# A change to a kernel

A Trainium2 kernel in raw Bass. Each change is traced through the code before it is run; then its result is given, and at the end why.

## The inputs

From the reference program:

~~~python
kernel_name = 'mk_flamingo_gated_d2_seqx_r8_f4d450'
~~~

The reference program's inputs, by name, type and shape:

~~~text
x: float32 [8, 56, 256]
ctx_2048: float32 [8, 1500, 256]
mask_1xSxS2_ff0: float32 [1, 56, 1500]
mask_BxS2_ik0: int32 [8, 1500]
g_xattn: float32 [2]
g_ffn: float32 [2]
L0_xattn_Wq: float32 [256, 2048]
L0_xattn_bq: float32 [2048]
L0_xattn_Wk: float32 [256, 512]
L0_xattn_bk: float32 [512]
L0_xattn_Wv: float32 [256, 512]
L0_xattn_bv: float32 [512]
L0_xattn_Wo: float32 [2048, 256]
L0_xattn_qn_w: float32 [128]
L0_xattn_kn_w: float32 [128]
L0_ffn_w_gate: float32 [1024, 256]
L0_ffn_w_up: float32 [1024, 256]
L0_ffn_w_down: float32 [256, 1024]
L1_xattn_Wq: float32 [256, 256]
L1_xattn_bq: float32 [256]
L1_xattn_Wk: float32 [256, 256]
L1_xattn_bk: float32 [256]
L1_xattn_Wv: float32 [256, 256]
L1_xattn_bv: float32 [256]
L1_xattn_Wo: float32 [256, 256]
L1_xattn_bo: float32 [256]
L1_xattn_ln_gamma: float32 [256]
L1_xattn_ln_beta: float32 [256]
L1_xattn_residual_scale: float32 []
L1_ffn_sw1: float32 [2, 256, 176]
L1_ffn_sb1: float32 [2, 176]
L1_ffn_sw2: float32 [2, 176, 256]
L1_ffn_sb2: float32 [2, 256]
L1_ffn_rw1: float32 [32, 256, 176]
L1_ffn_rb1: float32 [32, 176]
L1_ffn_rw2: float32 [32, 176, 256]
L1_ffn_rb2: float32 [32, 256]
L1_ffn_router_w: float32 [256, 32]
L1_ffn_router_b: float32 [32]
~~~

## The kernel

This version passes the check below. Parts that the changes do not touch are left out, as marked.

~~~python
import math
from contextlib import ExitStack
import concourse.bass as bass
from concourse import mybir
ALU = mybir.AluOpType
ACT = mybir.ActivationFunctionType
AX = mybir.AxisListType
F32 = mybir.dt.float32
F32R = mybir.dt.float32r
BF16 = mybir.dt.bfloat16
I32 = mybir.dt.int32
B, S, H = 8, 56, 256
# ... lines 13 to 17 left out
NT = T // TT
# ... lines 19 to 23 left out
NH, NKV, HD = 16, 4, 128
QG = NH // NKV * S
# ... lines 26 to 42 left out
    def link(self, ins):
        ins.then_inc(self.sem, 1)
        self.n += 1
        self.eng.wait_ge(self.sem, self.base + self.n)
def query_phase(nc, sem, keep, nxt, x_in, wq_in, bq_in, qw_in, kw_in, ident_in, q_scratch):
    with ExitStack() as ctx:
        sb = lambda name, shape, dt=F32: ctx.enter_context(nc.sbuf_tensor(name, shape, dt))
        x, ident, mhalf = keep["x"], keep["ident"], keep["mhalf"]
        wq = sb("wq", [P, KC, NH * HD])
        bq = sb("bq", [TT, NH * HD])
# ... lines 53 to 55 left out
        stats = sb("qa_stats", [TT, NT, 6])
        mv = sb("qa_mv", [TT, NT, 2])
        var = sb("qa_var", [TT, NT])
        rstd = sb("qa_rstd", [TT, NT])
        xn = sb("qa_xn", [TT, NT, H])
        xnT = sb("qa_xnT", [P, KC, T])
        q = sb("qa_q", [TT, NT, NH * HD])
        sq = sb("qa_sq", [TT, 2, 512])
        ssq = sb("qa_ssq", [TT, NT, NH])
        qvar = sb("qa_qvar", [TT, NT, NH])
        qr = sb("qa_qr", [TT, NT, NH])
        qT = sb("qa_qT", [P, 2, 2, NH, S])
# ... lines 68 to 70 left out
        dve_chain, var_ready, rstd_ready, xn_ready, xt_done, xt_copied = (sem(n) for n in (
# ... lines 72 to 93 left out
        def _(pool):
            pool.memset(mhalf[:, :], -0.5).then_inc(mhalf_set, 1)
            pool.wait_ge(mhalf_set, 1)
            pool.wait_ge(var_ready, 1)
            pool.tensor_tensor(rstd[:, :], var[:, :], mhalf[:TT, 0:NT], ALU.pow).then_inc(rstd_ready, 1)
            for t in range(NT):
                pool.wait_ge(qvar_ready, t + 1)
                pool.tensor_tensor(qr[:, t, :], qvar[:, t, :], mhalf[:TT, 0:NH], ALU.pow).then_inc(qr_ready, 1)
# ... lines 102 to 120 left out
        def _(pe):
            pe.wait_ge(loaded_id, 16)
            for t in range(NT):
                pe.wait_ge(xn_ready, t + 1)
                wait_for(pe, xt_copied, t - 1)
                for c in range(KC):
                    mm = pe.transpose(ps[t % 2][:, c * TT:(c + 1) * TT], xn[:, t, c * P:(c + 1) * P],
# ... lines 128 to 153 left out
        def _(dve):
            ch = Chain(dve, dve_chain)
            dve.wait_ge(loaded_x, 16)
            for t in range(NT):
                last = dve.bn_stats(stats[:, t, :], x[:, t, :])
            ch.link(last)
            for t in range(NT):
                last = dve.bn_aggr(mv[:, t, :], stats[:, t, :])
            ch.link(last)
            dve.tensor_scalar(var[:, :], mv[:, :, 1], 1e-5, None, ALU.add).then_inc(var_ready, 1)
            dve.wait_ge(rstd_ready, 1)
            for t in range(NT):
                dve.tensor_scalar(xn[:, t, :], x[:, t, :], mv[:, t, 0:1], rstd[:, t:t + 1],
                                  ALU.subtract, ALU.mult).then_inc(xn_ready, 1)
# ... lines 168 to 205 left out
def attention0_inputs(sem, sb, place, place_w, ctx_in, mask_in, wk_in, bk_in, wv_in, bv_in):
# ... lines 207 to 234 left out
    def split_low(dve):
# ... lines 236 to 238 left out
        for pc in range(2):
            cols = slice(pc * PW, (pc + 1) * PW)
# ... lines 241 to 245 left out
def attention0_phase(nc, sem, keep, pre, load_next, load_weights, ctx_in, q_scratch, o_scratch):
    with ExitStack() as ctx:
# ... lines 248 to 271 left out
        q_raw = sb("b_q", [P, NH * S])
        q_hi = [sb(f"b_q_hi{i}", [P, NH * S], F32R) for i in range(2)]
        q_lo = [sb(f"b_q_lo{i}", [P, NH * S], F32R) for i in range(2)]
        oT = sb("b_oT", [P, NH, 2, S])
# ... lines 276 to 531 left out
        def _(dve):
            def split(b, pc, par):
                dve.wait_ge(ctx_hi, b * PIECES + pc + 1)
                cols = slice(pc * PW, (pc + 1) * PW)
# ... lines 536 to 557 left out
            def keys_low(unit, i):
                b, g, _ = unit
                dve.wait_ge(kt_hi_ready, (b * NKV + g) * QUADS + i + 1)
                cols = slice(i * QW, (i + 1) * QW)
# ... lines 562 to 582 left out
            def outputs(u, g, par, pair):
# ... lines 584 to 586 left out
                dve.tensor_scalar(oT[:, g * NH // NKV:(g + 1) * NH // NKV, par, :],
# ... lines 588 to 639 left out
def layer_norm(dve, ch, x, stats, mv, var, var_ready, rstd_ready, rstd, out, out_ready, base, tiles=range(NT)):
    ts = slice(tiles[0], tiles[-1] + 1)
    for t in tiles:
        last = dve.bn_stats(stats[:, t, :], x[:, t, :])
    ch.link(last)
    for t in tiles:
        last = dve.bn_aggr(mv[:, t, :], stats[:, t, :])
    ch.link(last)
    dve.tensor_scalar(var[:, ts], mv[:, ts, 1], 1e-5, None, ALU.add).then_inc(var_ready, 1)
    dve.wait_ge(rstd_ready, base + 1)
    for t in tiles:
        dve.tensor_scalar(out[:, t, :], x[:, t, :], mv[:, t, 0:1], rstd[:, t:t + 1],
                          ALU.subtract, ALU.mult).then_inc(out_ready, 1)
def ffn0_phase(nc, sem, keep, wo_loaded, o_first_loaded, o_stored, w_loaded, nxt, o_scratch, gates_in, identb_in, had_in, wq1_in, bq1_in):
    with ExitStack() as ctx:
        sb = lambda name, shape, dt=F32: ctx.enter_context(nc.sbuf_tensor(name, shape, dt))
        x, ident, mhalf, gate = keep["x"], keep["ident"], keep["mhalf"], keep["gate"]
        q1T = keep["q1T"]
        oT = [keep["o_first"]] + [sb(f"c_oT{t}", [P, NH, TT]) for t in range(1, NT)]
        wo = keep["wo"]
        w_raw = keep["w_raw"]
        w3 = sb("c_w_ternary", [P, 3, 2048], BF16)
        wabs = sb("c_w_abs", [P, 4])
        wmean = sb("c_w_mean", [P, 4])
        wscale = sb("c_w_scale", [P, 4])
        ones = sb("c_ones", [P, P])
        gate_raw = sb("c_gate_raw", [P, 4])
        identb = sb("c_identb", [P, P], BF16)
        identf = sb("c_had", [P, P])
        stats = sb("c_stats", [TT, NT, 6])
        mv = sb("c_mv", [TT, NT, 2])
        var = sb("c_var", [TT, NT])
        rstd = sb("c_rstd", [TT, NT])
        xn = sb("c_xn", [TT, NT, H])
        amax = sb("c_amax", [TT, 2, NT])
        arec = sb("c_arec", [TT, 2, NT])
        ascale = sb("c_ascale", [TT, 2, NT])
        deq = sb("c_deq", [TT, 3, NT])
        xq = sb("c_xq", [TT, NT, H], BF16)
        xqT = sb("c_xqT", [P, NT, KC, TT], BF16)
        sg = sb("c_silu", [TT, NT, 2, 512])
        inter = sb("c_inter", [TT, NT, F0])
        iT = sb("c_interT", [P, NT, FC0, TT])
        u = [sb(f"c_had{i}", [TT, NT, FC0, P]) for i in range(1)]
        xq_t = u[0][:, :, 0:KC, :].rearrange("p t c d -> p t (c d)")
        zq = sb("c_zq", [TT, NT, F0], BF16)
        zT = sb("c_zT", [P, NT, FC0, TT], BF16)
        xnT = sb("c_xnT", [P, KC, T])
        wq1 = sb("c_wq1", [P, KC, H])
        bq1 = sb("c_bq1", [P, KC])
        ps = [ctx.enter_context(nc.psum_tensor(f"c_ps{i}", [P, 512], F32)) for i in range(8)]
        o_loaded = [o_first_loaded] + [sem(f"c_o_loaded{t}") for t in range(1, NT)]
        (c_loaded, gates_loaded) = (sem(n) for n in (
            "c_others_loaded", "c_gates_loaded"))
        (chain, gate_ready, wabs_ready, wsum_done, w_ready, wo_done) = (sem(n) for n in (
            "c_chain", "c_gate_ready", "c_wabs_ready", "c_wsum_done", "c_w_ready", "c_wo_done"))
        had_summed = sem("c_had_summed")
        (var_ready, rstd_ready, xn_ready, xq_ready, xqt_done, xqt_copied, gu_done, silu_done, inter_ready) = (
            sem(n) for n in ("c_var_ready", "c_rstd_ready", "c_xn_ready", "c_xq_ready", "c_xqT_done", "c_xqT_copied",
                             "c_gate_up_done", "c_silu_done", "c_inter_ready"))
        (it_done, it_copied, had_done, had_copied, zq_ready, zt_done, zt_copied, down_done, xnt_done, xnt_copied,
         q1_done, q1_copied) = (sem(n) for n in (
            "c_interT_done", "c_interT_copied", "c_had_done", "c_had_copied", "c_zq_ready", "c_zT_done",
            "c_zT_copied", "c_down_done", "c_xnT_done", "c_xnT_copied", "c_q1_done", "c_q1_copied"))
        block = ctx.enter_context(nc.Block())
        @block.sync
        def _(sp):
            for t in range(NT):
                if t > 0:
                    sp.wait_ge(o_stored, 16 * (t + 2))
                    sp.dma_start(oT[t][:, :, :], o_scratch[t].rearrange("p (h s) -> p h s", h=NH)).then_inc(o_loaded[t], 16)
                if t == 0:
                    sp.dma_start(gate_raw[:, :], gates_in.partition_broadcast(P)).then_inc(gates_loaded, 16)
            sp.dma_start(identb[:, :], identb_in).then_inc(c_loaded, 16)
            sp.dma_start(identf[:, :], had_in).then_inc(c_loaded, 16)
            sp.dma_start(wq1[:, :, :], wq1_in.rearrange("(c p) n -> p c n", p=P)).then_inc(c_loaded, 16)
            sp.dma_start(bq1[:, :], bq1_in).then_inc(c_loaded, 16)
            sp.wait_ge(wo_done, 1)
            nxt["load"](sp)
        def butterflies(eng, ch, t):
            eng.wait_ge(had_copied, 2 * t + 2)
            a, b = u[0][:, t], inter[:, t, :].rearrange("p (c d) -> p c d", d=P)
            for w in (4, 2, 1):
                av, bv_ = (v.rearrange("p (g two w) d -> p g two (w d)", two=2, w=w) for v in (a, b))
                eng.tensor_tensor(bv_[:, :, 0], av[:, :, 0], av[:, :, 1], ALU.add)
                ch.link(eng.tensor_tensor(bv_[:, :, 1], av[:, :, 0], av[:, :, 1], ALU.subtract))
# ... lines 726 to 736 stand in the diff
            act.wait_ge(gates_loaded, 16)
            act.activation(gate[:, :], gate_raw[:, :], ACT.Tanh).then_inc(gate_ready, 1)
            act.wait_ge(w_loaded, 48)
            for k in range(3):
                act.activation(w3[:, k, :], w_raw[:, k, :], ACT.Abs,
                               accum_out=wabs[:, k:k + 1]).then_inc(wabs_ready, 1)
            def tokens_to_columns(tiles):
                for t in tiles:
# ... lines 745 to 754 stand in the diff
                                   scale=deq[:, 0, t:t + 1]).then_inc(silu_done, 1)
            for t in range(NT):
                for n in range(2):
                    act.wait_ge(it_done, 2 * t + n + 1)
                    act.copy(iT[:, t, 4 * n:4 * n + 4, :],
                             ps[2 * t + n][:, 0:4 * TT].rearrange("p (c s) -> p c s", c=4)).then_inc(it_copied, 1)
            for t in range(NT):
                for n in range(2):
                    act.wait_ge(had_done, 2 * t + n + 1)
                    act.mul(u[0][:, t, 4 * n:4 * n + 4, :].rearrange("p c d -> p (c d)"), ps[2 * t + n][:TT, :],
                            float(F0) ** -0.5).then_inc(had_copied, 1)
            for t in range(NT):
                act.wait_ge(zt_done, t + 1)
                act.copy(zT[:, t, :, :], ps[2 * t].bitcast(BF16)[:, 0:FC0 * TT].rearrange("p (c s) -> p c s", c=FC0)
                         ).then_inc(zt_copied, 1)
            act.wait_ge(wo_done, NT)
            nxt["split_high"](act)
            for t in range(NT):
                act.wait_ge(xnt_done, t + 1)
                act.copy(xnT[:, :, t * TT:(t + 1) * TT], ps[2 * t][:, 0:KC * TT].rearrange("p (c s) -> p c s", c=KC)
                         ).then_inc(xnt_copied, 1)
        @block.tensor
        def _(pe):
            pe.wait_ge(wo_loaded, 16)
# ... lines 779 to 785 stand in the diff
                                   start=h == 0, stop=h == NH - 1)
                mm.then_inc(wo_done, 1)
            pe.wait_ge(c_loaded, 64)
            def tokens_to_columns(tiles):
                for t in tiles:
                    pe.wait_ge(xq_ready, t + 1)
                    for c in range(KC):
# ... lines 793 to 803 stand in the diff
                    else:
                        pe.wait_ge(inter_ready, t + 1)
                    for k in range(2):
                        for c in range(KC):
                            mm = pe.matmul(ps[2 * t + k][:TT, :], xqT[:, t, c, :],
                                           w3[:, k, c * F0 + n * 512:c * F0 + (n + 1) * 512],
                                           start=c == 0, stop=c == KC - 1)
                    mm.then_inc(gu_done, 1)
            for t in range(NT):
                pe.wait_ge(inter_ready, NT + t + 1)
                for n in range(2):
                    for j in range(4):
                        c = 4 * n + j
                        mm = pe.transpose(ps[2 * t + n][:, j * TT:(j + 1) * TT], inter[:, t, c * P:(c + 1) * P],
                                          ident[:TT, :TT])
                    mm.then_inc(it_done, 1)
            for t in range(NT):
                pe.wait_ge(it_copied, 2 * t + 2)
                for n in range(2):
                    for j in range(4):
                        mm = pe.matmul(ps[2 * t + n][:TT, j * P:(j + 1) * P], iT[:, t, 4 * n + j, :], identf[:, :],
                                       start=True, stop=True)
                    mm.then_inc(had_done, 1)
            pe.wait_ge(w_ready, 3)
            for t in range(NT):
                pe.wait_ge(zq_ready, t + 1)
                for c in range(FC0):
                    mm = pe.transpose(ps[2 * t].bitcast(BF16)[:, c * TT:(c + 1) * TT], zq[:, t, c * P:(c + 1) * P],
                                      identb[:TT, :TT])
                mm.then_inc(zt_done, 1)
                pe.wait_ge(zt_copied, t + 1)
                for c in range(FC0):
                    mm = pe.matmul(ps[2 * t + 1][:TT, 0:H], zT[:, t, c, :], w3[:, 2, c * H:(c + 1) * H],
                                   start=c == 0, stop=c == FC0 - 1)
                mm.then_inc(down_done, 1)
            for t in range(NT):
                pe.wait_ge(xn_ready, NT + t + 1)
                for c in range(KC):
                    mm = pe.transpose(ps[2 * t][:, c * TT:(c + 1) * TT], xn[:, t, c * P:(c + 1) * P], ident[:TT, :TT])
                mm.then_inc(xnt_done, 1)
            pe.wait_ge(xnt_copied, NT)
            for o in range(KC):
                for c in range(KC):
                    mm = pe.matmul(ps[2 * o][:, 0:T], wq1[:, c, o * P:(o + 1) * P], xnT[:, c, :],
                                   start=c == 0, stop=c == KC - 1)
                mm.then_inc(q1_done, 1)
        @block.vector
        def _(dve):
            ch = Chain(dve, chain)
            def ternary(k):
                ch.link(dve.tensor_scalar(w_raw[:, k, :], w_raw[:, k, :], wscale[:, k:k + 1], BIG, ALU.mult, ALU.add))
                ch.link(dve.tensor_scalar(w_raw[:, k, :], w_raw[:, k, :], BIG, 1.0, ALU.subtract, ALU.min))
                dve.tensor_scalar(w3[:, k, :], w_raw[:, k, :], -1.0, None, ALU.max).then_inc(w_ready, 1)
            dve.memset(ones[:, :], 1.0).then_inc(wabs_ready, 1)
            dve.wait_ge(gate_ready, 1)
            def scales(n, src, tiles):
                ts = slice(tiles[0], tiles[-1] + 1)
                for t in tiles:
                    last = dve.tensor_reduce(amax[:, n, t:t + 1], src(t), AX.X, ALU.max, apply_absolute_value=True)
                ch.link(last)
                ch.link(dve.tensor_scalar(amax[:, n, ts], amax[:, n, ts], 1e-5, None, ALU.max))
                ch.link(dve.reciprocal(arec[:, n, ts], amax[:, n, ts]))
                ch.link(dve.tensor_scalar(ascale[:, n, ts], arec[:, n, ts], 128.0, None, ALU.mult))
            def residual(t):
                dve.wait_ge(wo_done, t + 1)
                return dve.scalar_tensor_tensor(out=x[:, t, :], in0=ps[2 * t][:TT, 0:H], scalar=gate[:TT, 0:1],
                                                in1=x[:, t, :], op0=ALU.mult, op1=ALU.add)
            def unscale(tiles):
                ts = slice(tiles[0], tiles[-1] + 1)
                for k in range(2):
                    last = dve.tensor_scalar(deq[:, k, ts], amax[:, 0, ts], 1.0 / 128, wmean[:TT, k:k + 1],
                                             ALU.mult, ALU.mult)
                return last
            def quantised(n, tiles):
# ... lines 878 to 905 stand in the diff
                    dve.scalar_tensor_tensor(out=inter[:, t, n * 512:(n + 1) * 512], in0=ps[2 * t + 1][:TT, :],
                                             scalar=deq[:, 1, t:t + 1], in1=sg[:, t, n, :],
                                             op0=ALU.mult, op1=ALU.mult).then_inc(inter_ready, 1)
            ternary(2)
            ch.link(dve.tensor_scalar(wmean[:, 3:4], wmean[:, 2:3], gate[:, 2:3], 1.0 / 128, ALU.mult, ALU.mult))
            for t in range(NT):
                if t < NT - 1:
                    butterflies(dve, ch, t)
                else:
                    dve.wait_ge(had_summed, 3)
                scales(1, lambda t: inter[:, t, :], range(t, t + 1))
                dve.tensor_scalar(deq[:, 2, t:t + 1], amax[:, 1, t:t + 1], wmean[:TT, 3:4], None, ALU.mult)
                ch.link(dve.tensor_scalar(u[0][:, t].rearrange("p c d -> p (c d)"), inter[:, t, :],
                                          ascale[:, 1, t:t + 1], BIG, ALU.mult, ALU.add))
                dve.tensor_scalar(zq[:, t, :], u[0][:, t].rearrange("p c d -> p (c d)"), BIG, 127.0,
                                  ALU.subtract, ALU.min).then_inc(zq_ready, 1)
            for t in range(NT):
                dve.wait_ge(down_done, t + 1)
# ... lines 924 to 930 stand in the diff
                dve.wait_ge(q1_done, o + 1)
                dve.tensor_scalar(q1T[:, o, :], ps[2 * o][:, 0:T], bq1[:, o:o + 1], None, ALU.add).then_inc(q1_copied, 1)
            dve.wait_ge(q1_copied, KC)
PC1, CP1 = 3, 4
W1 = CP1 * CH
def attention1_inputs(sem, sb, place, ctx_in, mask_in, wk_in, bk_in, wv_in, bv_in, eye8_in, eye4_in):
    t = {"wkv": sb("d_wkv", [P, 2, KC, H]), "raw": place("d_ctx", NH * H, [2, KC, W1]), "w_loaded": sem("d_w_loaded"),
         "whi": sb("d_whi", [P, 2, KC, H], F32R), "wlo": sb("d_wlo", [P, 2, KC, H], F32R),
         "chi": place("d_ctx_hi", 0, [2, KC, W1], F32R), "clo": place("d_ctx_lo", 2 * KC * W1, [2, KC, W1], F32R),
         "bk": sb("d_bk", [P, KC]), "bv": sb("d_bv", [GW, NG1]), "eye8": sb("d_eye8", [P, 8]),
         "eye4": sb("d_eye4", [GW, HPG]), "mask_i": sb("d_mask_i", [CH, B, NC], I32), "m_loaded": sem("d_misc_loaded"),
         "w_hi": sem("d_w_hi"), "ctx_hi": sem("d_ctx_hi"), "ctx_lo": sem("d_ctx_lo"),
         "ctx_loaded": [sem(f"d_ctx_loaded{i}") for i in range(2)]}
    def load(sp):
        for k, w in enumerate((wk_in, wv_in)):
            sp.dma_start(t["wkv"][:, k], w.rearrange("(c p) n -> p c n", p=P)).then_inc(t["w_loaded"], 16)
        for pc in range(2):
            sp.dma_start(t["raw"][:, pc], ctx_in[0, :, pc * W1:(pc + 1) * W1].rearrange("(c p) s -> p c s", p=P)
                         ).then_inc(t["ctx_loaded"][pc], 16)
        for name, src in (("bk", bk_in), ("bv", bv_in), ("eye8", eye8_in), ("eye4", eye4_in)):
            sp.dma_start(t[name][:, :], src).then_inc(t["m_loaded"], 16)
        sp.dma_start(t["mask_i"][:, :, :], mask_in).then_inc(t["m_loaded"], 16)
    def split_high(act):
        act.wait_ge(t["w_loaded"], 32)
        act.copy(t["whi"][:, :, :, :], t["wkv"][:, :, :, :]).then_inc(t["w_hi"], 1)
        for pc in range(2):
            act.wait_ge(t["ctx_loaded"][pc], 16)
            act.copy(t["chi"][:, pc], t["raw"][:, pc]).then_inc(t["ctx_hi"], 1)
    def split_low(dve):
        dve.wait_ge(t["w_hi"], 1)
        dve.tensor_tensor(t["wlo"][:, :, :, :], t["wkv"][:, :, :, :], t["whi"].bitcast(F32)[:, :, :, :], ALU.subtract)
        for pc in range(2):
            dve.wait_ge(t["ctx_hi"], pc + 1)
            dve.tensor_tensor(t["clo"][:, pc], t["raw"][:, pc], t["chi"][:, pc].bitcast(F32), ALU.subtract
                              ).then_inc(t["ctx_lo"], 1)
    t["load"], t["split_high"], t["split_low"] = load, split_high, split_low
    return t
def attention1_phase(nc, sem, keep, place_w, pre, load_next, ctx_in):
    with ExitStack() as ctx:
        sb = lambda name, shape, dt=F32: ctx.enter_context(nc.sbuf_tensor(name, shape, dt))
        q1T, o1T = keep["q1T"], keep["o1T"]
        HW = 8 * S
        VW = GW + 2
        STEPS = 2 * NC
        HALF_AT = (0, 4, 8, 12, 16, 20)
        RECIPS = ((0, 2), (2, 4), (4, 6), (6, 7), (7, 8))
        AHEAD = 3
        whi, wlo, raw, chi, clo, ctx_loaded, w_hi, ctx_hi, ctx_lo = (
            pre[n] for n in ("whi", "wlo", "raw", "chi", "clo", "ctx_loaded", "w_hi", "ctx_hi", "ctx_lo"))
        bk, bv, eye8, eye4, mask_i, m_loaded = (pre[n] for n in ("bk", "bv", "eye8", "eye4", "mask_i", "m_loaded"))
        att = place_w("d_attend", 2 * KC * S2, [B, NC])[:CH]
        e_scale = sb("d_exp_scale", [CH, B, NC])
        e_bias = sb("d_exp_bias", [CH, B, NC])
        esc = sb("d_exp_scale_now", [CH, 2, NC])
        ebi = sb("d_exp_bias_now", [CH, 2, NC])
        k_hi = [place_w("d_kT_hi0", 0, [KC, S2], F32R), sb("d_kT_hi1", [P, KC, S2], F32R)]
        k_lo = [place_w("d_kT_lo0", KC * S2, [KC, S2], F32R), sb("d_kT_lo1", [P, KC, S2], F32R)]
        v_hi = [sb(f"d_v_hi{i}", [CH, NC, NG1, VW], F32R) for i in range(2)]
        v_lo = [sb(f"d_v_lo{i}", [CH, NC, NG1, VW], F32R) for i in range(2)]
        q1_hi = sb("d_q1_hi", [P, KC, T], F32R)
        q1_lo = q1T
        q_hi = [sb(f"d_q_hi{i}", [P, 2, 8, S], F32R) for i in range(2)]
        q_lo = [sb(f"d_q_lo{i}", [P, 2, 8, S], F32R) for i in range(2)]
        p = [sb(f"d_p{i}", [CH, HW]) for i in range(3)]
        p_hi = [sb(f"d_p_hi{i}", [CH, HW], F32R) for i in range(3)]
        p_lo = [sb(f"d_p_lo{i}", [CH, HW], F32R) for i in range(3)]
        ones = sb("d_ones", [P, GW])
        consts = sb("d_one_zero", [CH, 2, NC * NG1])
        den = sb("d_den", [P, NG1, HPG * S])
        o_m = sb("d_o_masked", [GW, NG1, HPG, S])
        d_m = sb("d_den_masked", [GW, NG1, HPG, S])
        dsum = sb("d_sums", [GW, NG1, T])
        bank = lambda name: ctx.enter_context(nc.psum_tensor(name, [P, 512], F32))
        ps_s = [bank(f"d_ps_s{i}") for i in range(4)]
        ps_r = [ps_s[2], ps_s[3]]
        ps_k, ps_v = bank("d_ps_k"), bank("d_ps_v")
        ps_o = [bank(f"d_ps_o{i}") for i in range(2)]
        prep, now_ready, q_ready, chain = (sem(n) for n in (
            "d_prepared", "d_now_ready", "d_q_ready", "d_chain"))
        (k_done, khi_ready, k_split, v_done, vhi_ready, v_split, s_done, exp_done, p_clipped, phi_ready,
# ... lines 1011 to 1043 left out
        def _(pool):
# ... lines 1045 to 1060 left out
            def finish(ch, n):
                b0, b1 = RECIPS[n]
                cols = slice(b0 * S, b1 * S)
# ... lines 1064 to 1215 left out
        def _(dve):
# ... lines 1217 to 1220 left out
            def half_out(b, par, h):
                pc, half = h // 2, h % 2
                dve.wait_ge(khi_ready, 6 * b + h + 1)
                cols = slice(pc * W1, (pc + 1) * W1)
# ... lines 1225 to 1254 left out
            def recip(n):
                cols = slice(RECIPS[n][0] * S, RECIPS[n][1] * S)
# ... lines 1257 to 1319 left out
def experts_phase(nc, sem, keep, pre, rw_in, rb_in, w1_in, b1_in, w2_in, b2_in, out):
# ... lines 1321 to 1326 left out
    with ExitStack() as ctx:
# ... lines 1328 to 1338 left out
        stats = sb("e_stats", [TT, NT, 6])
        mv = sb("e_mv", [TT, NT, 2])
        var = sb("e_var", [TT, NT])
        rstd = sb("e_rstd", [TT, NT])
        xn = sb("e_xn", [TT, NT, H])
# ... lines 1344 to 1372 left out
        (r_loaded, sent_set, var_ready, rstd_ready, xn_ready, wo_done, chain,
         xnt_done, xnt_copied, lg_done, max_ready, exp_done, gates_ready, gates_used, gt_copied,
         x_ready, stored) = (sem("e_" + n) for n in (
            "router_loaded", "sentinels_set", "var_ready", "rstd_ready",
            "xn_ready", "wo_done", "chain", "xnT_done", "xnT_copied", "logits_done", "max_ready", "exp_done",
# ... lines 1378 to 1407 left out
        def _(pool):
# ... lines 1409 to 1411 left out
            for n in range(2):
                pool.wait_ge(var_ready, n + 1)
                pool.tensor_tensor(rstd[:, :], var[:, :], mhalf[:TT, 0:NT], ALU.pow).then_inc(rstd_ready, 1)
# ... lines 1415 to 1462 left out
        def _(pe):
# ... lines 1464 to 1469 left out
            for t in range(NT):
                pe.wait_ge(xn_ready, t + 1)
                for c in range(KC):
                    mm = pe.transpose(ps[t][:, c * TT:(c + 1) * TT], xn[:, t, c * P:(c + 1) * P], ident[:TT, :TT])
# ... lines 1474 to 1524 left out
        def _(dve):
# ... lines 1526 to 1543 left out
            for t in range(NT):
# ... lines 1545 to 1554 left out
                last = dve.bn_stats(stats[:, t, :], dt)
            ch.link(last)
            for t in range(NT):
                last = dve.bn_aggr(mv[:, t, :], stats[:, t, :])
            ch.link(last)
            dve.tensor_scalar(var[:, :], mv[:, :, 1], 1e-5, None, ALU.add).then_inc(var_ready, 1)
            for t in range(NT):
                last = dve.scalar_tensor_tensor(out=dn[:, t, :], in0=d[:, t, :], scalar=mv[:, t, 0:1], in1=gamma[:, :],
                                                op0=ALU.subtract, op1=ALU.mult)
            ch.link(last)
            dve.wait_ge(rstd_ready, 1)
            for t in range(NT):
                last = dve.scalar_tensor_tensor(out=dn[:, t, :], in0=dn[:, t, :], scalar=rstd[:, t:t + 1], in1=beta[:, :],
# ... lines 1568 to 1571 left out
            layer_norm(dve, ch, x, stats, mv, var, var_ready, rstd_ready, rstd, xn, xn_ready, 1)
# ... lines 1573 to 1635 left out
def flamingo_program(nc, a, out):
    with ExitStack() as ctx:
# ... lines 1638 to 1649 left out
        place = shared_area(nc, sb, "area", max(2 * KC * S2, NH * H + 2 * KC * W1))
        place_w = shared_area(nc, sb, "area_w", max(3 * KC * NKV * 2 * HD, 3 * KC * F0, 2 * KC * S2 + B * NC))
        keep["w_raw"] = place_w("w_raw", 0, [3, KC * F0])
        keep["wo"] = place("wo", 0, [NH, H])
        keep["o_first"] = place("o_first", NH * H, [NH, TT])
        q_scratch = nc.dram_tensor("q_scratch", [B, P, NH, S], F32).ap()
        o_scratch = nc.dram_tensor("o_scratch", [NT, P, NH * TT], F32).ap()
        with ExitStack() as ctx0:
# ... lines 1658 to 1663 left out
            def load_output_product(sp):
# ... lines 1665 to 1667 left out
                sp.dma_start(keep["o_first"][:, :, :], o_scratch[0].rearrange("p (h s) -> p h s", h=NH)
# ... lines 1669 to 1738 left out
~~~

## The check

Each version is built for the chip and then run in the instruction-level simulator with its race detector on. The run must end, and the outputs must be finite and agree with the reference within bounds. A version can fail by a data race, a semaphore race, a deadlock, NaN or inf, wrong values, a read of memory that it has not written, or a refusal by the build. The simulator fills memory that was never written with NaN and refuses most reads of bytes that still belong to an earlier tile.

## Change 1, to the kernel above

~~~diff
--- before.py
+++ after.py
@@ -726,11 +726,11 @@
                 a, b = b, a
         @block.gpsimd
         def _(pool):
-            for n in range(3):
+            for n in range(4):
                 pool.wait_ge(var_ready, n + 1)
-                ts = (slice(0, NT // 2), slice(NT // 2, NT), slice(0, NT))[n]
+                ts = (slice(0, 2), slice(2, 3), slice(3, NT), slice(0, NT))[n]
                 pool.tensor_tensor(rstd[:, ts], var[:, ts], mhalf[:TT, ts], ALU.pow).then_inc(rstd_ready, 1)
-                if n == 1:
+                if n == 2:
                     butterflies(pool, Chain(pool, had_summed), NT - 1)
         @block.scalar
         def _(act):
@@ -745,10 +745,10 @@
                     act.wait_ge(xqt_done, t + 1)
                     act.copy(xqT[:, t, :, :], ps[2 * t].bitcast(BF16)[:, 0:KC * TT].rearrange("p (c s) -> p c s", c=KC)
                              ).then_inc(xqt_copied, 1)
-            tokens_to_columns(range(NT // 2))
+            tokens_to_columns(range(NT - 1))
             for n in range(2):
                 for t in range(NT):
-                    if n == 0 and t == NT // 2:
+                    if n == 0 and t == NT - 1:
                         tokens_to_columns(range(t, NT))
                     act.wait_ge(gu_done, n * NT + t + 1)
                     act.activation(sg[:, t, n, :], ps[2 * t][:TT, :], ACT.Silu,
@@ -779,7 +779,7 @@
             for t in range(NT):
                 pe.wait_ge(o_loaded[t], 16)
                 for h in range(NH):
-                    if t == NT - 2 and h == 3 * NH // 4:
+                    if t == 1 and h == 0:
                         pe.wait_ge(wabs_ready, 4)
                         pe.matmul(ps[7][:, 0:3], ones[:, :], wabs[:, 0:3], start=True, stop=True).then_inc(wsum_done, 1)
                     mm = pe.matmul(ps[2 * t][:TT, 0:H], oT[t][:, h, :], wo[:, h, :],
@@ -793,11 +793,11 @@
                         mm = pe.transpose(ps[2 * t].bitcast(BF16)[:, c * TT:(c + 1) * TT], xq[:, t, c * P:(c + 1) * P],
                                           identb[:TT, :TT])
                     mm.then_inc(xqt_done, 1)
-            tokens_to_columns(range(NT // 2))
+            tokens_to_columns(range(NT - 1))
             pe.wait_ge(w_ready, 2)
             for n in range(2):
                 for t in range(NT):
-                    if n == 0 and t == NT // 2:
+                    if n == 0 and t == NT - 1:
                         tokens_to_columns(range(t, NT))
                     if n == 0:
                         pe.wait_ge(xqt_copied, t + 1)
@@ -878,28 +878,24 @@
                 layer_norm(dve, ch, x, stats, mv, var, var_ready, rstd_ready, rstd, xn, xn_ready, n, tiles)
                 dve.wait_ge(xn_ready, tiles[-1] + 1)
                 scales(0, lambda t: xn[:, t, :], tiles)
-                if n == 1:
-                    ch.link(unscale(tiles))
+                ch.link(unscale(tiles))
                 for t in tiles:
                     last = dve.tensor_scalar(xq_t[:, t, :], xn[:, t, :], ascale[:, 0, t:t + 1], BIG, ALU.mult, ALU.add)
                 ch.link(last)
                 for t in tiles:
                     dve.tensor_scalar(xq[:, t, :], xq_t[:, t, :], BIG, 127.0, ALU.subtract, ALU.min).then_inc(xq_ready, 1)
-            halves = range(0, NT // 2), range(NT // 2, NT)
-            for t in halves[0]:
-                last = residual(t)
-            ch.link(last)
-            quantised(0, halves[0])
+            residual(0)
             dve.wait_ge(wsum_done, 1)
             ch.link(dve.tensor_scalar(wmean[:, 0:3], ps[7][:, 0:3], 1.0 / (F0 * H), 1e-5, ALU.mult, ALU.max))
             ch.link(dve.reciprocal(wscale[:, 0:3], wmean[:, 0:3]))
-            ch.link(unscale(halves[0]))
             ternary(0)
             ternary(1)
-            for t in halves[1]:
-                last = residual(t)
-            ch.link(last)
-            quantised(1, halves[1])
+            ch.link(residual(1))
+            quantised(0, range(2))
+            ch.link(residual(2))
+            quantised(1, range(2, 3))
+            ch.link(residual(3))
+            quantised(2, range(3, NT))
             for n in range(2):
                 for t in range(NT):
                     dve.wait_ge(silu_done, n * NT + t + 1)
@@ -924,7 +920,7 @@
                 last = dve.scalar_tensor_tensor(out=x[:, t, :], in0=ps[2 * t + 1][:TT, 0:H], scalar=deq[:, 2, t:t + 1],
                                                 in1=x[:, t, :], op0=ALU.mult, op1=ALU.add)
             ch.link(last)
-            layer_norm(dve, ch, x, stats, mv, var, var_ready, rstd_ready, rstd, xn, xn_ready, 2)
+            layer_norm(dve, ch, x, stats, mv, var, var_ready, rstd_ready, rstd, xn, xn_ready, 3)
             dve.wait_ge(c_loaded, 64)
             nxt["split_low"](dve)
             for o in range(KC):
~~~

### Trace

1. The hunks in order.
 - gpsimd: the `rstd` loop goes from 3 to 4 trips. Slices are (0:2, 2:3, 3:4, 0:4), touching `var_ready`, `rstd_ready`, `var`, `rstd`, `mhalf`; the butterflies move to n == 2.
 - scalar: `tokens_to_columns` splits into tiles 0..NT-2, then NT-1 (`xqt_done`, `xqt_copied`, `xqT`, `ps[2t]`).
 - tensor: the weight-sum matmul into `ps[7]` moves to t == 1, h == 0 (`wabs_ready`, `wsum_done`).
 - tensor: the transposes get the same split as scalar.
 - vector: `unscale` runs in every `quantised`; the order becomes residual(0), means, ternary(0), ternary(1), residual(1), then three quantised groups with residuals 2 and 3 between them.
 - vector: the last `layer_norm` takes base 3.

2. Constants: B·S = 448. `ps[2 * t + 1]` over eight banks, with final use of `ps[7]`, fits NT = 4 and TT = 112. `PW`-type names do not matter here. With NT = 4 the groups are {0,1}, {2}, {3}, matching the pool's slices.

3. The normalisation handshake. `layer_norm` does `.then_inc(var_ready, 1)` once per call, then `dve.wait_ge(rstd_ready, base + 1)`.
 - Call base 0: var[:,0:2], var_ready 1, pool n=0 writes rstd[:,0:2], rstd_ready 1.
 - Base 1: var[:,2:3], 2, rstd[:,2:3], 2.
 - Base 2: var[:,3:4], 3, rstd[:,3:4], 3.
 - Base 3: var[:,0:4], 4, rstd[:,0:4], 4.

 Every column the DVE reads as `rstd[:, t:t + 1]` is written in that trip. The last pool trip overwrites rstd only after var_ready 4, which the DVE raises after its earlier rstd reads and their `xn_ready` wait. `mhalf[:TT, 0:NH]` is used elsewhere, so columns 0..3 exist. Both SBUF operands and the output are legal for GPSIMD.

4. Can the pool's butterflies block a needed rstd? They come after n == 2, wait `had_copied` for 2·3+2 = 8, and raise `had_summed` to 3. Before n == 2 nothing else is waited for, so rstd for tile 3 is out before them. The fourth trip comes after them, and the DVE reaches base 3 only after `dve.wait_ge(had_summed, 3)`. Placed at n == 1 they would have deadlocked; at n == 2 they do not.

5. `xn_ready` counts: 2 after the first group, 3, 4, then 8 at the end. `dve.wait_ge(xn_ready, tiles[-1] + 1)` gives 2, 3, 4. PE's `NT + t + 1` gives 5..8. All consistent, with one producer.

6. The early weight sum. PE at t=1 has passed `o_loaded[1]`, then waits `wabs_ready` 4: three from ACT's Abs and one from the DVE's memset of `ones`. ACT waits only `gates_loaded` and `w_loaded` 48. The DVE's memset precedes all its waits. SP issues the gate load in trip 0 without waiting on PE. No cycle inside this phase is closed by the earlier wait. Who issues the weight loads is left out, but ACT needs them before all its work here other than the gate Tanh anyway.

7. Does the `ps[7]` write collide? Before h == 0 of t = 1, PE has written only `ps[0]`, so the single start/stop group opens in another bank with no accumulation open. The DVE may be reading `ps[0]` in residual(0), a different bank. The DVE reads `ps[7]` after `wsum_done` 1. PE next writes `ps[7]` in gate/up at t = 3, after `w_ready` 2, and the DVE raises w_ready after the linked read of `ps[7]`. PE's wo products meanwhile go to 2, 4, 6. Closed.

8. DVE start. `residual(0)` is no longer linked. The Trainium skill warns that consecutive DVE operations do not make a read-after-write safe without a semaphore. The next reader of `x[:, 0, :]` is bn_stats in quantised(0). Between them stand several links and finally `ch.link(residual(1))`. The queue is strict FIFO through one pipeline, and a wait on a later DVE instruction's completion stands after residual(0); x[:,0] is landed. The neighbouring wmean instruction touches `ps[7]` and wmean, not x.

9. Ternary before quantised. `wscale` comes from a linked reciprocal. `w3[:, k, :]` holds ACT's Abs output until overwritten; wabs_ready, the PE matmul, then `wsum_done` order that. `w_raw` in place is linked at each step. The last instruction of each ternary raises `w_ready`; its PE reader waits 2. ternary(2) stays after gate/up, with wscale[:,2] already computed.

10. Is `unscale` now reading something not ready in any group? It reads `amax[:, 0, ts]`, linked in `scales`, and `wmean[:TT, k:k+1]`, linked before quantised(0). It writes `deq[:, 0:2, ts]`, and the link follows the last of the two. The removed explicit `unscale(halves[0])` is replaced by the call in group 0. ACT reads `deq[:, 0, t]` after gu_done(t), which rests on xqt_copied, xqt_done and xq_ready(t+1), raised after that link. The DVE's own read of deq[:,1,t] comes later still. Tiles 0..3 are all covered.

11. Residuals: quantised(1) sees x[:,2] after `ch.link(residual(2))`, which waits wo_done 3; quantised(2) sees x[:,3] after wo_done 4. PE finishes all wo groups without waiting on residuals, so no cycle. Transposes reuse `ps[2t]` only after xq_ready t+1, which is after that tile's residual read: for t=2 `ps[4]`, for t=3 `ps[6]`.

12. PE and ACT loops together. PE transposes 0, 1, 2, waits w_ready 2, then t=0 (xqt_copied 1, banks 0 and 1), t=1 (2 and 3), t=2 (4 and 5). At t=3 it waits xq_ready 4, transposes into `ps[6]`, waits xqt_copied 4, writes 6 and 7. ACT copies for xqt_done 1..3, does silu for gu_done 1, 2, 3, then copies on xqt_done 4 and does silu on gu_done 4. ACT's tile-3 copy needs gu_done 3, which PE raises before its tile-3 wait. Had only one side changed, they would have locked; both split at NT-1.

13. Scratch and reloads. `xq_t` is a view of `u[0]`; single-tile slices are disjoint, and ACT writes u[0] only after had_done, downstream of every xq_ready. SP's next-phase load still waits `wo_done` 1. It may overwrite `o_first`, read only by PE's t=0 group; the inserted sum matmul does not touch that area or carry wo_done. ACT's later split still waits wo_done NT.

14. The n == 1 pass waits `inter_ready` t+1, raised after the DVE's read of `ps[2t+1]` and after silu read `ps[2t]`. This order is untouched by the regrouping, so no bank conflict appears.

15. Weighing. No count, bank or operand fails to match. The riskiest new access is the early `ps[7]` sum with its DVE read, closed by `dve.wait_ge(wsum_done, 1)` and `pe.wait_ge(w_ready, 2)`; next is the unlinked residual(0), closed by `ch.link(residual(1))`. Arithmetic per tile is unchanged, so the values should stay the same. The forecast is a pass.

Verdict before the run: it passes the check (chance of passing: 94 in 100).

### Result

The version passed the check.

## Why change 1 passed

A near version deadlocked:

~~~text
DeadlockException: Deadlock detected!
simulate(): machine quiescent with 70 timeline(s) still parked — deadlock:
  core 0 I-6532: parked on SemWait { wait: SyncWait { sync_type: semaphore, id: 188, ant_name: Some("c_had_copied"), wait_mode: sem_ge_imm, wait_value: Some(8), wait_reg: None }, receive_overhead_ns: 35 }
  core 0 I-6566: parked on SemWait { wait: SyncWait { sync_type: semaphore, id: 180, ant_name: Some("c_xqT_done"), wait_mode: sem_ge_imm, wait_value: Some(4), wait_reg: None }, receive_overhead_ns: 8 }
[cut]
~~~

From that version to this one:

~~~diff
--- before.py
+++ after.py
@@ -731,5 +731,5 @@
                 ts = (slice(0, 2), slice(2, 3), slice(3, NT), slice(0, NT))[n]
                 pool.tensor_tensor(rstd[:, ts], var[:, ts], mhalf[:TT, ts], ALU.pow).then_inc(rstd_ready, 1)
-                if n == 1:
+                if n == 2:
                     butterflies(pool, Chain(pool, had_summed), NT - 1)
         @block.scalar
~~~

The easiest place to break was the Pool queue. It must issue the `rstd` powers for all three tile groups before `butterflies(pool, Chain(pool, had_summed), NT - 1)`. That call opens with `eng.wait_ge(had_copied, 2 * t + 2)`, which is 8 for t = 3, and everything behind it on the queue waits too. The line that keeps this right is `if n == 2:`, because trip 2 writes `rstd[:, 3:4]` and raises `rstd_ready` to 3 first. The rule comes from the code: a wait must not stand ahead of the work that leads to its own increment.

The near version differs only in `if n == 1:`. There Pool parks with `rstd_ready` at 2, and the third `layer_norm` waits for 3. So `xq_ready` never reaches 4, PE never transposes tile 3, and ACT never passes `act.wait_ge(xqt_done, t + 1)`. No `had_copied` increment can follow. The message shows both ends of this cycle: `c_had_copied` at 8 is the butterflies' wait, and `c_xqT_done` at 4 is ACT's wait for tile 3. The DVE and PE waits between them are read from the code, since the message is cut.

Splitting PE and ACT alike at `NT - 1`, with base 3 in the last `layer_norm`, keeps the other counts matched. The simulator pass does not settle the chip.

The trace in hindsight. Step 4 decided it: it named the wait for 8 and said that placement at n == 1 would deadlock, which the near run shows. Steps 3 and 12 supply the matching counts. Step 12 is false in "Had only one side changed, they would have locked": by the printed waits, `xq_ready` 3 and 4 depend on no silu, PE's gate/up matmuls of the n == 0 pass wait for `xqt_copied` t + 1 and for no silu, and with either side left at `NT // 2` the transposes and copies still reach 4. Step 8 is false in "`residual(0)` is no longer linked". In the old code `ch.link(last)` followed the loop over tiles 0 and 1, so it linked only residual(1); residual(0) had no link of its own before the change either. Step 8's protection through `ch.link(residual(1))` is unaffected. Step 2's NT = 4 and TT = 112 rest on left-out lines, though the parked values 8 and 4 agree with NT = 4. Step 6 leaves open who issues the weight loads; the simulator pass settles that those waits are met there.

To carry over. When a tile loop is split into more groups, check that an in-order queue issues every group's handshake before it enters a wait whose increment depends on the last group, and move any trip-number condition along with the trip count.
